# A change to a kernel

A Trainium2 kernel in raw Bass. Each change is traced through the code before it is run; then its result is given, and at the end why.

## The inputs

The reference program's inputs, by name, type and shape:

~~~text
x: float32 [32, 256, 128]
adj: float32 [32, 256, 256]
L0_gnn_w_se: float32 [3, 128]
L0_gnn_b_se: float32 [3]
L0_gnn_conv1_w: float32 [128, 128, 1]
L0_gnn_bn1_g: float32 [128]
L0_gnn_bn1_b: float32 [128]
L0_gnn_bn1_m: float32 [128]
L0_gnn_bn1_v: float32 [128]
L0_gnn_conv2_w: float32 [128, 128, 17]
L0_gnn_bn2_g: float32 [128]
L0_gnn_bn2_b: float32 [128]
L0_gnn_bn2_m: float32 [128]
L0_gnn_bn2_v: float32 [128]
L0_gnn_w_msg: float32 [128, 128]
L0_gnn_b_msg: float32 [128]
L0_gnn_w_ih: float32 [384, 256]
L0_gnn_b_ih: float32 [384]
L0_gnn_w_hh: float32 [384, 128]
L0_gnn_b_hh: float32 [384]
~~~

## The kernel

This version passes the check below. Parts that the changes do not touch are left out, as marked.

~~~python
from contextlib import ExitStack
import numpy as np
import concourse.bass as bass
from concourse import mybir
ALU = mybir.AluOpType
ACT = mybir.ActivationFunctionType
F32 = mybir.dt.float32
F32R = mybir.dt.float32r
P = 128
B = 32
N = 256
TAPS = 17
PAD = 8
EPS = 1e-5
GB = 8
NG = B // GB
C = GB * N
PH = 4
NI = N // PH
J = (N + 2 * PAD) // PH
JP = PAD // PH
CH = 512
NC = C // CH
MB = N // P
NB = CH // P
TG = TAPS // 4
SL = GB * J
QS = SL // NC
KIND = 16
Q = GB // 4
MW = P + 4
D2, D3, H3, F0, F1, F2, F3, E1, E3 = range(9)
NS = 9
S01, S02, S13, S23, S0123 = range(4, 9)
NSUM = 5
PRODUCTS = [
    (H3, S0123, True), (D2, S02, True), (D3, S13, False),
    (E1, S01, True), (F0, 0, True), (F1, 1, False),
    (E3, S23, False), (F2, 2, False), (F3, 3, False),
]
NP = len(PRODUCTS)
G1, G2, B1, B2, M1, M2, V1, V2, BIR, BIZ, BHR, BHZ, BHN, BIN = range(14)
KNM = 14
NPAR = 15
ISD1, ISD2, SC1, SC2, SH1, SH2, TM1, TM2, BR, BZ, BH, NSC2 = range(12)
NVEC = 12
W1, HHR, HHZ, HHN, ICR, ICZ, ICN, IMR, IMZ, IMN = range(10)
NW = 10
NF = 2
WARM = 14
SQH, SQL = 12, 13
def build(nc, xt_d, xn_d, adj_d, first_d, wsm_d, wcv_d, idn_d, bmsg_d, out_d):
    with ExitStack() as ctx:
        def sb(name, shape, dt=F32):
            return ctx.enter_context(nc.sbuf_tensor(name, shape, dt))
        def sem(name):
            return ctx.enter_context(nc.semaphore(name))
        x = sb("x", [P, C])
        xr = sb("xr", [P, 4, CH])
        xs, r = xr[:, 0:2, :], xr[:, 2:4, :]
        x_hi, x_lo = sb("x_hi", [P, C], F32R), sb("x_lo", [P, C], F32R)
        xn = sb("xn", [P, C // P, P])
        adj = sb("adj", [P, 2, 2, MB, N])
        H = sb("H", [P, PH, SL])
        EF = sb("EF", [P, 2, 10, QS])
# ... lines 66 to 69 left out
        w_hi, w_lo = w_hl[:, 0], w_hl[:, 1]
        first = sb("first", [P, P + MW + NPAR])
        w_first, wm, cst = first[:, 0:P], first[:, P:P + MW], first[:, P + MW:]
# ... lines 73 to 76 left out
        S = sb("S", [P, Q, MB, 4, 4])
        sq3, sq, sqn = sb("sq3", [P, MB * 4, 3]), sb("sq", [P, MB * 4, 1]), sb("sqn", [P, MB * 4, 1])
        U = sb("U", [P, 2, MB, 4, 32], F32R)
        LR = sb("LR", [P, 2, N], F32R)
# ... lines 81 to 84 left out
        A = [z[:, 0], r[:, 0], z[:, 1], r[:, 1]]
# ... lines 86 to 104 left out
        bank = [ctx.enter_context(nc.psum_tensor(f"bank{i}", [P, CH], F32)) for i in range(8)]
        conv1_bank = bank[0]
# ... lines 107 to 114 left out
        conv1_first_bank = [bank[0], bank[2], bank[3], bank[4]]
        lr_first_bank = [bank[5], bank[0]]
        msg_first_bank = [bank[1], bank[0], bank[2], bank[3]]
        x_loaded = [sem(f"x_loaded{k}") for k in range(NC)]
        xs_loaded = [sem(f"xs_loaded{s}") for s in range(2)]
# ... lines 120 to 123 left out
        first_loaded, gatesw_loaded = sem("first_loaded"), sem("gatesw_loaded")
        warm_ready = sem("warm_ready")
        pconst_ready, eps_added, pool_step = sem("pconst_ready"), sem("eps_added"), sem("pool_step")
        vec_ready, setup_step = sem("vec_ready"), sem("setup_step")
        whi_ready, small_ready, gatesw_ready = sem("whi_ready"), sem("small_ready"), sem("gatesw_ready")
        tapsum_ready, cwhi_ready, cw_ready = sem("tapsum_ready"), sem("cwhi_ready"), sem("cw_ready")
        xhi_ready, x_ready = sem("xhi_ready"), sem("x_ready")
        conv1_done, h_ready = sem("conv1_done"), sem("h_ready")
# ... lines 132 to 137 left out
        h3hi_ready, h3_ready = sem("h3hi_ready"), sem("h3_ready")
# ... lines 139 to 153 left out
        block = ctx.enter_context(nc.Block())
        def chunk(t, k):
            return t[:, k * CH:(k + 1) * CH]
        def nodes(t, b, mb):
            return t[:, b * N + mb * P:b * N + (mb + 1) * P]
        def both_blocks(bank):
            return bank[:, 0:MB * MW].rearrange("p (m c) -> p m c", m=MB)
        def part(t, s, k):
            return t[:, s, k * QS:(k + 1) * QS]
        def phase(t, c):
            return t[:, :].rearrange("p (b c i) -> p c b i", b=GB, c=PH)[:, c]
        def inner(c):
            return H[:, c, :].rearrange("p (b j) -> p b j", b=GB)[:, :, JP:JP + NI]
        def grid(t):
            return t.rearrange("p (b i) -> p b i", b=GB)
        def odd_e(k):
            return EF[:, k % 2, 0:4, :].rearrange("p (a two) j -> p a two j", two=2)[:, :, 1, :]
        def f32(ap):
            return ap.bitcast(F32)
        @block.sync
        def _(sp):
            def load_x(g, k):
                sp.dma_start(chunk(x, k), xt_d[g, :, k * CH:(k + 1) * CH]).then_inc(x_loaded[k], 16)
            def load_xs(g, k):
                sp.dma_start(xs[:, k % 2], xt_d[g, :, k * CH:(k + 1) * CH]).then_inc(xs_loaded[k % 2], 16)
            def load_xn(g, k):
                sp.dma_start(xn[:, NB * k:NB * k + NB, :],
                             xn_d[g, :, NB * k:NB * k + NB, :]).then_inc(xn_loaded[k], 16)
            def load_adj(g, pair):
                sp.dma_start(adj[:, pair % 2], adj_d[g, pair]).then_inc(adj_loaded[pair % 2], 16)
            def store(g, k):
                sp.wait_ge(out_ready, 4 * g + k + 1)
                sp.dma_start(out_d[g, :, NB * k:NB * k + NB, :],
                             xn[:, NB * k:NB * k + NB, :]).then_inc(out_stored[k], 16)
            def store_last(g):
                def rows(a, b):
                    return out_d[g, :, a:b, :], xn[:, a:b, :]
                sp.wait_ge(out_ready, 4 * g + 1)
                sp.dma_start(*rows(0, NB)).then_inc(out_stored[0], 16)
                for k in (1, 2):
                    sp.wait_ge(act_out_ready, k)
                    sp.dma_start(*rows(NB * k, NB * k + NB)).then_inc(out_stored[k], 16)
                k = NC - 1
                sp.wait_ge(out_ready, 4 * g + 2)
                sp.dma_start(*rows(NB * k, NB * k + 2)).then_inc(out_stored[k], 16)
                sp.wait_ge(act_out_ready, 3)
                sp.dma_start(*rows(NB * k + 2, NB * k + NB)).then_inc(out_stored[k], 16)
            def load_adj_late(g, pair):
                sp.wait_ge(a_ready, 8 * g + 2 * pair - 2)
                load_adj(g, pair)
            sp.dma_start(first[:, :], first_d[:, :]).then_inc(first_loaded, 16)
            sp.dma_start(bmsg, bmsg_d[:, :]).then_inc(bias_loaded, 16)
            sp.dma_start(taps[:, :, :], wcv_d[:, 0:TAPS - 1, :]).then_inc(taps_loaded, 16)
# ... lines 207 to 249 left out
            with sp.Fori(0, NG - 2) as g:
                group(g, True)
            group(NG - 2, False)
            store_last(NG - 1)
            for k in range(NC):
                sp.wait_ge(out_stored[k], 16 * NG + (16 if k == NC - 1 else 0))
        @block.tensor
        def _(pe):
            def mm(out, lhs, rhs, start=False, stop=False):
                return nc.tensor.matmul(out, lhs, rhs, start=start, stop=stop, skip_group_check=True)
            def three(out, w_h, w_l, v_h, v_l, start, stop):
                mm(out, w_h, v_h, start=start)
                mm(out, w_h, v_l)
                return mm(out, w_l, v_h, stop=stop)
            def conv1(g, k, first=False):
                pe.wait_ge(x_ready, 4 * g + k + 1)
                if k >= 1 and not first:
                    pe.wait_ge(h_ready, 4 * g + k)
                out = conv1_first_bank[k] if first else conv1_bank
                three(out[:, :], w_hi[:, W1, :], w_lo[:, W1, :], chunk(x_hi, k), chunk(x_lo, k),
                      True, True).then_inc(conv1_done, 1)
            def messages(g, b, first=False):
                if first and b >= 4:
                    pe.wait_ge(msg_ready, b - 3)
                elif first and b >= 1:
                    pe.wait_ge(h_ready, b)
                elif b >= 2:
                    pe.wait_ge(msg_ready, 8 * g + b - 1)
                out, k = both_blocks(msg_first_bank[b % 4] if first else msg_bank[b % 2]), b // 2
                src = xr[:, k] if first else xs[:, k % 2]
                rows = bmsg_r[:, :].rearrange("p (o d) -> p o d", o=1).broadcast_to([P, MB, MW])
                mm(out, ones_r[:, :], rows, start=True)
                for mb in range(MB):
                    at = (b % 2) * N + mb * P
                    last = mm(out[:, mb], src[:, at:at + P], wm[:, :], stop=(mb == MB - 1))
                last.then_inc(msg_done, 1)
            def turn_rows(g, q, first=False):
                pe.wait_ge(rows_ready, 2 * g + q + 1)
                out = (lr_first_bank if first else lr_bank)[q]
                for i in range(2):
                    for mb in range(MB):
                        last = nc.tensor.transpose(out[:, i * N + mb * P:i * N + (mb + 1) * P],
                                                   f32(U[:, i, mb]).rearrange("p b k -> p (b k)"), idn[:, :])
                last.then_inc(lr_done, 1)
            def distances(g, q, first=False):
                pe.wait_ge(lr_ready, 2 * g + q + 1)
                if q == 1:
# ... lines 297 to 306 left out
            def gather(g, b, first):
                pair = b // 2
                pe.wait_ge(a_ready, 8 * g + b + 1)
                if b == 0:
                    pe.wait_ge(lr_ready, 2 * g + (1 if first else 2))
                elif b == 2:
                    if first:
# ... lines 314 to 375 left out
            def mix_stage(g, first):
                for n in range(NP):
                    conv2(g, n, first)
                    if first:
                        first_between(n)
                    elif n == 0:
                        turn(g - 1, NC - 1, False)
                        pe.wait_ge(z_ready, 4 * g)
                        pe.wait_ge(hn_ready, 4 * g)
                        pe.wait_ge(narg_ready, 4 * g)
                        distances(g, 0)
                        pe.wait_ge(msg_ready, 8 * g + 7)
                        turn_rows(g, 1)
                    if n == 3 and not first:
                        distances(g, 1)
                    if n >= 1 and not first:
                        gather(g, n - 1, first)
            def gates(g, k, last):
                xk, mk, ck = ((chunk(a, k), chunk(b, k)) for a, b in ((x_hi, x_lo), (m_hi, m_lo), (c_hi, c_lo)))
                def part(out, w, v, start=False, stop=False):
                    return three(out[:, :], w_hi[:, w, :], w_lo[:, w, :], v[0], v[1], start, stop)
                if k >= 1:
# ... lines 398 to 428 left out
            def turn(g, k, last):
                pe.wait_ge(f_ready, 4 * g + k + 1)
                if k == 2 and not last:
                    pe.wait_ge(lr_ready, 2 * g + 3)
                elif k in (1, 2):
                    pe.wait_ge(y_ready, 4 * g + k)
                elif k == NC - 1 and not last:
                    pe.wait_ge(h_ready, 4 * g + 8)
                for j in range(NB):
                    turned = nc.tensor.transpose(turn_bank[k][:, j * P:(j + 1) * P],
                                                 r[:, k % 2, j * P:(j + 1) * P], idn[:, :])
                turned.then_inc(turn_done, 1)
            def gates_final(g):
                k = NC - 1
                xk, mk, ck = ((chunk(a, k), chunk(b, k)) for a, b in ((x_hi, x_lo), (m_hi, m_lo), (c_hi, c_lo)))
                def part(out, w, v, start=False, stop=False):
                    return three(out[:, :], w_hi[:, w, :], w_lo[:, w, :], v[0], v[1], start, stop)
                pe.wait_ge(r_ready, 4 * g + k)
# ... lines 447 to 459 left out
            def turn_final(g):
                k = NC - 1
                for h in range(2):
                    pe.wait_ge(f_ready, 4 * g + k + 1 + h)
                    for j in range(2 * h, 2 * h + 2):
                        turned = nc.tensor.transpose(turn_final_bank[h][:, j * P:(j + 1) * P],
                                                     r[:, k % 2, j * P:(j + 1) * P], idn[:, :])
                    turned.then_inc(turn_done, 1)
            def gru_stage(g, last):
                for k in range(NC):
                    if last and k == NC - 1:
                        gates_final(g)
                        turn_final(g)
                    else:
                        gates(g, k, last)
                        if k >= 1:
                            turn(g, k - 1, last)
                    if not last:
                        messages(g + 1, 2 * k)
                        messages(g + 1, 2 * k + 1)
            def warm(n):
                for _ in range(n):
                    mm(bank[7][:, :], ones_r[:, :], ones_r[:, :].rearrange("p (o d) -> p o d", o=1).broadcast_to([P, 4, P]),
                       start=True, stop=True)
            pe.wait_ge(warm_ready, 2)
            warm(WARM)
            pe.wait_ge(small_ready, 1)
            for k in range(NC):
                conv1(0, k, True)
            pe.wait_ge(small_ready, 2)
            for b in range(4):
                messages(0, b, True)
            mix_stage(0, True)
            pe.wait_ge(gatesw_ready, 1)
            with pe.Fori(0, NG - 1) as g:
                gru_stage(g, False)
                mix_stage(g + 1, False)
            gru_stage(NG - 1, True)
        @block.scalar
        def _(act):
            def v(c):
                return vec[:, c:c + 1]
            def split_x(g, k, first):
                if first:
                    act.wait_ge(xs_loaded[min(k, 1)], 16)
                    src = xr[:, k]
                else:
                    act.wait_ge(xs_loaded[k % 2], 32 * g + 16 * (k // 2))
                    src = xs[:, k % 2]
                    act.wait_ge(gx_done, 4 * g + k - 3)
                nc.scalar.activation(chunk(x_hi, k), src, ACT.Copy).then_inc(xhi_ready, 1)
            def relu1(g, k, first=False):
                act.wait_ge(conv1_done, 4 * g + k + 1)
                src = (conv1_first_bank[k] if first else conv1_bank)[:, :].rearrange("p (b c i) -> p b c i", b=2, c=PH)
                dst = H[:, :, :].rearrange("p c (b j) -> p b c j", b=GB)[:, 2 * k:2 * k + 2, :, JP:JP + NI]
                nc.scalar.activation(dst, src, ACT.Relu, bias=v(SH1), scale=v(SC1)).then_inc(h_ready, 1)
            def message(g, b, first=False):
                act.wait_ge(msg_done, 8 * g + b + 1)
                out = both_blocks(msg_first_bank[b % 4] if first else msg_bank[b % 2])
                nc.scalar.activation(msg[:, b], out[:, :, 0:P], ACT.Relu)
                nc.scalar.activation(S[:, b // 4, :, b % 4, :], out[:, :, P:MW], ACT.Copy).then_inc(msg_ready, 1)
            def operands(g, q, first=False):
                act.wait_ge(lr_done, 2 * g + q + 1)
                if q == 1:
                    act.wait_ge(dist_done, 8 * g + 4)
                src = (lr_first_bank if first else lr_bank)[q]
                nc.scalar.activation(LR[:, :, :], src[:, :].rearrange("p (i n) -> p i n", i=2),
                                     ACT.Copy).then_inc(lr_ready, 1)
            def weights(g, b):
                act.wait_ge(dist_done, 8 * g + b + 1)
                if b >= 4:
                    act.wait_ge(nmp_done, 8 * g + b - 3)
                nc.scalar.activation(A[b % 4], dist_bank[b % 4][:, :], ACT.Exp).then_inc(exp_ready, 1)
            def sums_hi(g, pair):
                act.wait_ge(nmp_done, 8 * g + 2 * pair + 2)
                nc.scalar.activation(chunk(m_hi, pair), nmp_bank[pair % 2][:, :], ACT.Copy).then_inc(mhi_ready, 1)
            def h3_hi(g, k):
                act.wait_ge(h_ready, 4 * g + k + 1)
                nc.scalar.activation(part(V_hi, H3, k), part(H, 3, k), ACT.Copy).then_inc(h3hi_ready, 1)
            def d_hi(g, k):
                act.wait_ge(d_ready, 4 * g + k + 1)
                nc.scalar.activation(V_hi[:, D2:D3 + 1, k * QS:(k + 1) * QS], EF[:, k % 2, 8:10, :],
                                     ACT.Copy).then_inc(vahi_ready, 1)
            def slot_high(slot, src, done, n):
                act.wait_ge(done, n)
                nc.scalar.activation(V_hi[:, slot, :], src, ACT.Copy).then_inc(slot_hi, 1)
            def late_hi(g, k):
                act.wait_ge(ef_ready, 4 * g + k - 3)
                nc.scalar.activation(V_hi[:, F0:F3 + 1, k * QS:(k + 1) * QS], EF[:, k % 2, 4:8, :], ACT.Copy)
                nc.scalar.activation(V_hi[:, E1:E3 + 1, k * QS:(k + 1) * QS], odd_e(k), ACT.Copy).then_inc(vbhi_ready, 1)
            def shared(g, j, first):
                act.wait_ge(conv2_done, NP * g + 3 * j + 1)
                if j == 2:
                    act.wait_ge(prod_used, 6 * g + 2)
                if first and j == 0:
                    act.wait_ge(cw_ready, 2)
                src, dst = conv2_bank[(3 * j) % 2][:, :], (S_first if first else S_later)[j]
                nc.scalar.activation(dst, src, ACT.Identity,
                                     bias=(v(SH2) if j == 0 else 0.0), scale=v(SC2)).then_inc(s_ready, 1)
            def relu2(g, c):
                act.wait_ge(t_ready, 4 * g + c + 1)
                nc.scalar.activation(phase(c_hi, c), inner(c), ACT.Relu).then_inc(chi_ready, 1)
            def mix_stage(g, first):
                if first:
                    slot_high(E1, E_all[:, 1], elow_ready, 1)
                    shared(g, 0, first)
                    slot_high(F0, F_one, slot_diff, 1)
                    operands(0, 0, True)
                    tap_hi(0)
                    tap_hi(1)
                    act.wait_ge(hhr_ready, 1)
                    weights(g, 0)
                    weights(g, 1)
                    slot_high(F1, F_one, slot_diff, 2)
                    weights(g, 2)
                    weights(g, 3)
                    sum_hi(3)
                    slot_high(E3, E_all[:, 3], ehigh_ready, 1)
                    shared(g, 1, first)
                    operands(g, 1, True)
                    tap_hi(2)
                    slot_high(F2, F_one, slot_diff, 3)
                    tap_hi(3)
                    weights(g, 4)
                    sums_hi(g, 0)
                    weights(g, 5)
                    slot_high(F3, F_one, slot_diff, 4)
                    sums_hi(g, 1)
                else:
                    late_hi(g, 2)
                    weights(g, 0)
                    weights(g, 1)
                    late_hi(g, 3)
                    shared(g, 0, first)
                    operands(g, 1)
                    weights(g, 2)
                    weights(g, 3)
                    sums_hi(g, 0)
                    shared(g, 1, first)
                    weights(g, 4)
                    sums_hi(g, 1)
                    weights(g, 5)
                relu2(g, 0)
                weights(g, 6)
                shared(g, 2, first)
                relu2(g, 1)
                weights(g, 7)
                if first:
                    gates_hi()
                sums_hi(g, 2)
                relu2(g, 2)
                sums_hi(g, 3)
                relu2(g, 3)
            def normalise(g, k, js=range(NB)):
                act.wait_ge(shift_ready, k)
                for j in js:
                    n = NB * k + j
                    last = nc.scalar.activation(xn[:, n, :], xn[:, n, :], ACT.Identity, bias=shift[:, k, j:j + 1],
                                                scale=rstd[:, n:n + 1])
                last.then_inc(act_out_ready, 1)
            def gru_stage(g, last):
                for k in range(NC):
                    final = last and k == NC - 1
                    if not last:
                        split_x(g + 1, k, False)
                        if k == NC - 1:
                            operands(g + 1, 0)
                    act.wait_ge(rhn_done, 4 * g + k + 1)
                    nc.scalar.activation(r[:, k % 2, :], r_bank[:, :], ACT.Tanh, bias=v(BR), scale=0.5).then_inc(r_ready, 1)
                    nc.scalar.activation(hn[:, k % 2, :], hn_bank[:, :], ACT.Identity, bias=v(BH),
                                         scale=0.5).then_inc(hn_ready, 1)
                    if not last and k in (1, 2):
                        late_hi(g + 1, k - 1)
                    if not last:
                        relu1(g + 1, k)
                        h3_hi(g + 1, k)
                    if not final:
                        act.wait_ge(z_done, 4 * g + k + 1)
                        nc.scalar.activation(z[:, k % 2, :], z_bank[:, :], ACT.Tanh, bias=v(BZ),
                                             scale=0.5).then_inc(z_ready, 1)
                    act.wait_ge(narg_ready, 4 * g + k + 1)
                    nc.scalar.activation(hn[:, k % 2, :], hn[:, k % 2, :], ACT.Tanh,
                                         bias=cst[:, BIN:BIN + 1]).then_inc(n_ready, 1)
                    if not last:
                        message(g + 1, 2 * k)
                        d_hi(g + 1, k)
                        message(g + 1, 2 * k + 1)
                    if final:
                        act.wait_ge(z_done, 4 * g + k + 1)
                        for h in range(2):
                            half = slice(h * N, (h + 1) * N)
                            nc.scalar.activation(z[:, k % 2, half], z_bank[:, half], ACT.Tanh, bias=v(BZ),
                                                 scale=0.5).then_inc(z_ready, 1)
                        normalise(g, 1)
                        normalise(g, 2)
                        normalise(g, 3, (2, 3))
            act.dma_start(xr[:, 0], xt_d[0, :, 0:CH]).then_inc(xs_loaded[0], 16)
            rest = xr[:, 1:4, :].rearrange("p k n -> p (k n)")
            act.dma_start(rest, xt_d[0, :, CH:]).then_inc(xs_loaded[1], 16)
            act.wait_ge(first_loaded, 16)
            nc.scalar.activation(w_hi[:, 0, :], w_first, ACT.Copy).then_inc(whi_ready, 1)
            split_x(0, 0, True)
            split_x(0, 1, True)
            sums = cw_hi[:, TAPS:, :].rearrange("p (s g) o -> p s g o", g=TG)
            def sum_hi(s):
                nc.scalar.activation(sums[:, s], tapsum[s], ACT.Copy).then_inc(cwhi_ready, 1)
            def tap_hi(f):
                dst, src = (t[:, 0:TAPS - 1, :].rearrange("p (g k) o -> p g k o", k=4)[:, :, f] for t in (cw_hi, taps))
                nc.scalar.activation(dst, src, ACT.Copy).then_inc(cwhi_ready, 1)
            def gates_hi():
                act.wait_ge(gatesw_loaded, 16)
                nc.scalar.activation(w_hi[:, NF:, :], w_rest.rearrange("p (a b) -> p a b", b=P),
                                     ACT.Copy).then_inc(whi_ready, 1)
            act.wait_ge(bn1_ready, 1)
            relu1(0, 0, True)
            h3_hi(0, 0)
            for k in (1, 2, 3):
                relu1(0, k, True)
            act.wait_ge(tapsum_ready, 1)
            sum_hi(4)
            nc.scalar.activation(cw_hi[:, TAPS - 1:TAPS, :], last_tap, ACT.Copy).then_inc(cwhi_ready, 1)
            for k in (1, 2, 3):
                h3_hi(0, k)
            message(0, 0, True)
            message(0, 1, True)
            act.wait_ge(tapsum_ready, 2)
            sum_hi(1)
            d_hi(0, 0)
            d_hi(0, 1)
            message(0, 2, True)
            message(0, 3, True)
            sum_hi(0)
            d_hi(0, 2)
            d_hi(0, 3)
            act.wait_ge(tapsum_ready, 3)
            sum_hi(2)
            act.wait_ge(hhr_loaded, 16)
            nc.scalar.activation(w_hi[:, 1, :], w_hhr, ACT.Copy).then_inc(whi_ready, 1)
            for b in range(4, 8):
                message(0, b, True)
# ... lines 700 to 706 left out
        def _(pool):
            def rsqrt(dst, src, eps, n):
                shape = [P, dst.shape[1]]
                nc.gpsimd.tensor_tensor(dst, src, eps.broadcast_to(shape), ALU.add).then_inc(eps_added, 1)
                pool.wait_ge(eps_added, n)
                return nc.gpsimd.tensor_tensor(dst, dst, pconst[:, 2:3].broadcast_to(shape), ALU.pow)
            def pair(t, c):
                return t[:, c:c + 2]
            steps = [0]
            def step(dst, a, b, op):
                nc.gpsimd.tensor_tensor(dst, a, b, op).then_inc(pool_step, 1)
                steps[0] += 1
                pool.wait_ge(pool_step, steps[0])
            for c, value in enumerate((EPS, 4.0 * EPS, -0.5, 0.5, -1.0)):
                nc.gpsimd.memset(pconst[:, c:c + 1], value).then_inc(pconst_ready, 1)
            pool.wait_ge(pconst_ready, 5)
            pool.wait_ge(first_loaded, 16)
            rsqrt(pair(vec, ISD1), pair(cst, V1), pconst[:, 0:1], 1).then_inc(eps_added, 1)
            pool.wait_ge(eps_added, 2)
# ... lines 726 to 733 left out
            def chunk_rstd(g, k):
                pool.wait_ge(mv_ready, 4 * g + k + 1)
                rsqrt(rstd[:, NB * k:NB * k + NB], mv[:, NB * k:NB * k + NB, 1], pconst[:, 1:2],
                      4 * g + k + 3).then_inc(rstd_ready, 1)
# ... lines 738 to 743 left out
        def _(dve):
            steps = [0]
            def step(ins):
                steps[0] += 1
                ins.then_inc(setup_step, 1)
                dve.wait_ge(setup_step, steps[0])
            def v(c):
                return vec[:, c:c + 1]
            def con(c, n=P):
                return cst[0:n, c:c + 1]
            TT, TS, STT = nc.vector.tensor_tensor, nc.vector.tensor_scalar, nc.vector.scalar_tensor_tensor
            def setup_small():
                rows = H[:, :, :].rearrange("p c (b j) -> p (c b) j", b=GB)
                nc.vector.memset(f32(ones_r[:, :]), 0.0).then_inc(warm_ready, 1)
                dve.wait_ge(warm_ready, 1)
                nc.vector.memset(f32(ones_r[0:2, :]), 1.0).then_inc(warm_ready, 1)
                nc.vector.memset(rows[:, :, 0:JP], 0.0)
                nc.vector.memset(rows[:, :, JP + NI:J], 0.0)
                nc.vector.memset(f32(U[:, :, :, :, :]), 0.0)
                step(nc.vector.memset(f32(bmsg_r[:, :]), 0.0))
                nc.vector.memset(f32(U[:, 0, :, :, SQH + 2:SQL + 3]), 1.0)
                step(nc.vector.memset(f32(U[:, 1, :, :, SQH:SQL + 1]), 1.0))
                dve.wait_ge(whi_ready, 1)
                TT(w_lo[:, 0, :], w_first, f32(w_hi[:, 0, :]), ALU.subtract).then_inc(small_ready, 1)
            def setup_messages():
                dve.wait_ge(bias_loaded, 16)
                step(nc.vector.tensor_copy(bmsg_r[0:2, :], bmsg))
                dve.wait_ge(first_loaded, 16)
                STT(bmsg_r[0:2, :], f32(bmsg_r[0:2, :]), con(KNM, 2), bmsg, ALU.mult,
                    ALU.add).then_inc(small_ready, 1)
            def setup_bias():
                dve.wait_ge(vec_ready, 1)
                step(TS(v(NSC2), v(SC2), -1.0, None, ALU.mult))
            def setup_sum(i, a, b):
                t = taps[:, :, :].rearrange("p (g k) o -> p g k o", k=4)
                return TT(tapsum[i], t[:, :, a, :], t[:, :, b, :], ALU.add)
            def setup_hhr_lo():
                dve.wait_ge(whi_ready, 2)
                TT(w_lo[:, 1, :], w_hhr, f32(w_hi[:, 1, :]), ALU.subtract).then_inc(hhr_ready, 1)
            def setup_gates_lo():
                dve.wait_ge(whi_ready, 3)
                TT(w_lo[:, NF:, :], w_rest.rearrange("p (a b) -> p a b", b=P), f32(w_hi[:, NF:, :]),
                   ALU.subtract).then_inc(gatesw_ready, 1)
            lo_sums, hi_sums = (c[:, TAPS:, :].rearrange("p (s g) o -> p s g o", g=TG) for c in (cw_lo, cw_hi))
            def setup_sum_lo(s, n):
                dve.wait_ge(cwhi_ready, n)
                return TT(lo_sums[:, s], tapsum[s], f32(hi_sums[:, s]), ALU.subtract)
            def setup_last_tap_lo(n):
                dve.wait_ge(cwhi_ready, n)
                return TT(cw_lo[:, TAPS - 1:TAPS, :], last_tap, f32(cw_hi[:, TAPS - 1:TAPS, :]),
                          ALU.subtract)
            def setup_tap_lo(f, n):
                dve.wait_ge(cwhi_ready, n)
                dst, src, hi = (t[:, 0:TAPS - 1, :].rearrange("p (g k) o -> p g k o", k=4)[:, :, f]
                                for t in (cw_lo, taps, cw_hi))
                return TT(dst, src, f32(hi), ALU.subtract)
            def split_x(g, k, first):
                if not (first and k >= 2):
                    dve.wait_ge(xhi_ready, 4 * g + k + (1 if first else -1))
                src = xr[:, k] if first else xs[:, k % 2]
                TT(chunk(x_lo, k), src, f32(chunk(x_hi, k)), ALU.subtract).then_inc(x_ready, 1)
            def shifted(a, n, q):
                flat = H[:, :, :].rearrange("p a b -> p (a b)")
                at = a * SL + q * QS + 1
                return flat[:, at:at + n * SL].rearrange("p (a b) -> p a b", a=n)[:, :, 0:QS]
            def early_differences(g, k):
                dve.wait_ge(h_ready, 4 * g + k + 1)
                TT(EF[:, k % 2, 8, :], part(H, 2, k), part(H, 3, k), ALU.subtract)
                TT(EF[:, k % 2, 9, :], part(H, 3, k), shifted(0, 1, k)[:, 0], ALU.subtract).then_inc(d_ready, 1)
            def h3_lo(g, k):
                dve.wait_ge(h3hi_ready, 4 * g + k + 1)
                TT(part(V_lo, H3, k), part(H, 3, k), f32(part(V_hi, H3, k)), ALU.subtract).then_inc(h3_ready, 1)
            def d_lo(g, k):
                cols = slice(k * QS, (k + 1) * QS)
                dve.wait_ge(vahi_ready, 4 * g + k + 1)
                TT(V_lo[:, D2:D3 + 1, cols], EF[:, k % 2, 8:10, :], f32(V_hi[:, D2:D3 + 1, cols]),
                   ALU.subtract).then_inc(va_ready, 1)
            def slots_e_low():
                TT(E_all[:, 0:2], H[:, 0:2, :], H[:, 2:4, :], ALU.subtract).then_inc(elow_ready, 1)
            def slots_e_high():
                flat = H[:, :, :].rearrange("p a b -> p (a b)")
                TT(E_all[:, 2:4], H[:, 2:4, :], flat[:, 1:2 * SL + 1].rearrange("p (a b) -> p a b", a=2),
                   ALU.subtract).then_inc(ehigh_ready, 1)
            def slot_f(c, used):
                if c < 2:
                    dve.wait_ge(*((elow_ready, 1), (ehigh_ready, 1))[c])
                if used:
                    dve.wait_ge(slot_lo, used)
                nxt = E_all[:, c + 1] if c < 3 else ef[:, 1:SL + 1]
                TT(F_one, E_all[:, c], nxt, ALU.subtract).then_inc(slot_diff, 1)
            def slot_low(slot, src, n):
                dve.wait_ge(slot_hi, n)
                TT(V_lo[:, slot, :], src, f32(V_hi[:, slot, :]), ALU.subtract).then_inc(slot_lo, 1)
            def late_differences_e(g, k):
                cols = slice(k * QS, (k + 1) * QS)
                TT(EF[:, k % 2, 0:2, :], H[:, 0:2, cols], H[:, 2:4, cols], ALU.subtract)
                TT(EF[:, k % 2, 2:4, :], H[:, 2:4, cols], shifted(0, 2, k), ALU.subtract).then_inc(e_ready, 1)
            def late_differences_f(g, k):
                dve.wait_ge(e_ready, 4 * g + k - 3)
                first_e = EF[:, k % 2, :, :].rearrange("p a b -> p (a b)")[:, 1:QS + 1]
                TT(EF[:, k % 2, 7, :], EF[:, k % 2, 3, :], first_e, ALU.subtract)
                TT(EF[:, k % 2, 4:7, :], EF[:, k % 2, 0:3, :], EF[:, k % 2, 1:4, :], ALU.subtract).then_inc(ef_ready, 1)
            def late_lo(g, k):
                cols = slice(k * QS, (k + 1) * QS)
                dve.wait_ge(vbhi_ready, 4 * g + k - 3)
                TT(V_lo[:, F0:F3 + 1, cols], EF[:, k % 2, 4:8, :], f32(V_hi[:, F0:F3 + 1, cols]), ALU.subtract)
                TT(V_lo[:, E1:E3 + 1, cols], odd_e(k), f32(V_hi[:, E1:E3 + 1, cols]),
                   ALU.subtract).then_inc(vb_ready, 1)
            def rows(g, q, first=False):
                dve.wait_ge(msg_ready, 8 * g + 4 * q + 4)
                if not first or q == 1:
# ... lines 855 to 876 left out
            def mask(g, b):
                if b % 2 == 0:
                    dve.wait_ge(adj_loaded[b // 2 % 2], 32 * g + 16 * (b // 4) + 16)
                dve.wait_ge(exp_ready, 8 * g + b + 1)
                TT(A[b % 4], A[b % 4], adj[:, b // 2 % 2, b % 2].rearrange("p m n -> p (m n)"),
                   ALU.mult).then_inc(a_ready, 1)
            def sums_lo(g, pair):
                dve.wait_ge(mhi_ready, 4 * g + pair + 1)
                TT(chunk(m_lo, pair), nmp_bank[pair % 2][:, :], f32(chunk(m_hi, pair)),
                   ALU.subtract).then_inc(m_ready, 1)
            def product(g, j, side, first):
                n = 3 * j + 1 + side
                dve.wait_ge(s_ready, 3 * g + j + 1)
                dve.wait_ge(conv2_done, NP * g + n + 1)
                if j == 0 and side == 0 and not first:
                    dve.wait_ge(vb_ready, 4 * g)
                P1 = P1_first if first else P1_later
                dst = grid(P1[:, side, :]) if j == 0 else inner(2 * (j - 1) + side)
                src, shr = conv2_bank[n % 2][:, :], (S_first if first else S_later)[j]
                STT(dst, grid(src), v(NSC2 if side else SC2), grid(shr), ALU.mult, ALU.add).then_inc(prod_used, 1)
            def conv_sum(g, c, first):
                j, side = 1 + c // 2, c % 2
                t, p1 = inner(c), grid((P1_first if first else P1_later)[:, side, :])
                dve.wait_ge(prod_used, 6 * g + 2 * j + side + 1)
                if c < 2:
                    TT(t, p1, t, ALU.add).then_inc(t_step, 1)
                    dve.wait_ge(t_step, 4 * g + 2 * c + 1)
                    TT(t, t, phase(x, c), ALU.add).then_inc(t_ready, 1)
                    TT(p1, p1, phase(x, c + 2), ALU.add).then_inc(t_step, 1)
                else:
                    dve.wait_ge(t_step, 4 * g + 2 * (c - 2) + 2)
                    TT(t, p1, t, ALU.subtract).then_inc(t_ready, 1)
            def conv_lo(g, c):
                dve.wait_ge(chi_ready, 4 * g + c + 1)
                STT(phase(c_lo, c), inner(c), 0.0, f32(phase(c_hi, c)), ALU.max, ALU.subtract).then_inc(c_ready, 1)
            def node_rows(k):
                return xn[:, NB * k:NB * k + NB, :]
            def residual(g, k):
                dve.wait_ge(turn_done, 4 * g + k + 1)
                dve.wait_ge(xn_loaded[k], 16 * g + 16)
                STT(node_rows(k), node_rows(k), 4.0, turn_bank[k][:, :].rearrange("p (a d) -> p a d", a=NB), ALU.mult,
                    ALU.add).then_inc(y_ready, 1)
            def norm_stats(g, k):
                dve.wait_ge(y_ready, 4 * g + k + 1)
                for j in range(NB):
                    last = nc.vector.bn_stats(stats[:, NB * k + j, :], node_rows(k)[:, j, :])
                last.then_inc(stats_ready, 1)
            def norm_mean(k):
                for j in range(NB * k, NB * k + NB):
                    last = nc.vector.bn_aggr(mv[:, j, :], stats[:, j, :])
                last.then_inc(mv_ready, 1)
            def normalise(g, k, js=range(NB)):
                dve.wait_ge(rstd_ready, 4 * g + k + 1)
                for j in js:
                    y, n = node_rows(k)[:, j, :], NB * k + j
                    last = TS(y, y, mv[:, n, 0:1], rstd[:, n:n + 1], ALU.subtract, ALU.mult)
                last.then_inc(out_ready, 1)
            def norm_shift(g, k):
                at = slice(NB * k, NB * k + NB)
                dve.wait_ge(rstd_ready, 4 * g + k + 1)
                STT(shift[:, k, :], mv[:, at, 0], -1.0, rstd[:, at], ALU.mult, ALU.mult).then_inc(shift_ready, 1)
            def final_chunk(g):
# ... lines 939 to 949 left out
                dve.wait_ge(n_ready, 4 * g + k + 1)
                TT(rk, chunk(x, k), hk, ALU.subtract).then_inc(diff_ready, 1)
                dve.wait_ge(stats_ready, 4 * g + k)
                norm_mean(k - 1)
# ... lines 954 to 958 left out
                for h in range(2):
# ... lines 960 to 963 left out
                    src = turn_final_bank[h][:, h * N:(h + 1) * N].rearrange("p (a d) -> p a d", a=2)
                    STT(rows, rows, 4.0, src, ALU.mult, ALU.add).then_inc(y_ready, 1)
                norm_shift(g, k - 1)
                for h in range(2):
# ... lines 968 to 975 left out
            def mix_stage(g, prev):
                def norm(what, *args):
                    if prev is not None:
                        what(*args)
                def stats_done(k):
                    norm(lambda: dve.wait_ge(stats_ready, 4 * prev + k + 1))
                first = prev is None
                def late_differences(k):
                    late_differences_e(g, k)
                    late_differences_f(g, k)
# ... lines 986 to 1041 left out
                for k in range(NC):
                    dve.wait_ge(x_loaded[k], 16 * g + 16)
                conv_sum(g, 0, first)
                norm(normalise, prev, 2)
                sums_lo(g, 1)
                product(g, 1, 1, first)
                mask(g, 5)
                if first:
                    slot_low(F3, F_one, 6)
                    setup_tap_lo(3, 10).then_inc(cw_ready, 1)
                conv_sum(g, 1, first)
                conv_lo(g, 0)
                mask(g, 6)
                norm(normalise, prev, 3)
                sums_lo(g, 2)
                conv_lo(g, 1)
                product(g, 2, 0, first)
                mask(g, 7)
                if first:
                    setup_gates_lo()
                conv_sum(g, 2, first)
                conv_lo(g, 2)
                product(g, 2, 1, first)
                conv_sum(g, 3, first)
                sums_lo(g, 3)
                conv_lo(g, 3)
            def gru_stage(g, last):
                for k in range(NC):
                    if last and k == NC - 1:
                        final_chunk(g)
                        continue
                    rk, zk, hk = r[:, k % 2, :], z[:, k % 2, :], hn[:, k % 2, :]
                    if last and k == 2:
                        normalise(g, 0)
                    if not last and k == 0:
                        split_x(g + 1, 0, False)
                    if not last and k == 2:
                        rows(g + 1, 0)
                    dve.wait_ge(r_ready, 4 * g + k + 1)
                    dve.wait_ge(hn_ready, 4 * g + k + 1)
                    STT(hk, rk, 1.0, hk, ALU.add, ALU.mult).then_inc(gated_ready, 1)
                    if not last and k in (1, 2):
                        late_lo(g + 1, k - 1)
                    if not last and k == NC - 1:
                        early_differences(g + 1, k)
                        h3_lo(g + 1, k)
                    dve.wait_ge(gated_ready, 4 * g + k + 1)
                    dve.wait_ge(in_done, 4 * g + k + 1)
                    TT(hk, hk, in_bank[:, :], ALU.add).then_inc(narg_ready, 1)
                    if k >= 1:
                        residual(g, k - 1)
                    if not last and k < NC - 1:
                        early_differences(g + 1, k)
                        h3_lo(g + 1, k)
                    dve.wait_ge(n_ready, 4 * g + k + 1)
                    TT(rk, chunk(x, k), hk, ALU.subtract).then_inc(diff_ready, 1)
                    if not last and k < 2:
                        late_differences_e(g + 1, k)
                    dve.wait_ge(diff_ready, 4 * g + k + 1)
                    dve.wait_ge(z_ready, 4 * g + k + 1)
                    STT(rk, zk, -1.0, rk, ALU.add, ALU.mult).then_inc(f_ready, 1)
                    if last and k >= 1:
                        norm_stats(g, k - 1)
                        dve.wait_ge(stats_ready, 4 * g + k)
                        norm_mean(k - 1)
                    if not last:
                        if k < 2:
                            late_differences_f(g + 1, k)
                        if k < NC - 1:
                            split_x(g + 1, k + 1, False)
                        d_lo(g + 1, k)
            setup_small()
            split_x(0, 0, True)
            dve.wait_ge(xs_loaded[1], 16)
            for k in (2, 3):
                step(nc.vector.tensor_copy(chunk(x_hi, k), xr[:, k]))
            for k in (1, 2, 3):
                split_x(0, k, True)
            setup_messages()
            h3_lo(0, 0)
            dve.wait_ge(taps_loaded, 32)
            setup_sum(0, 0, 1)
            step(setup_sum(3, 2, 3))
            TT(tapsum[4], tapsum[0], tapsum[3], ALU.add).then_inc(tapsum_ready, 1)
            setup_sum(1, 0, 2).then_inc(tapsum_ready, 1)
            setup_sum_lo(4, 1)
            setup_last_tap_lo(2).then_inc(cw_ready, 1)
            for k in (1, 2, 3):
                h3_lo(0, k)
            for k in (0, 1):
                early_differences(0, k)
            setup_bias()
            setup_sum_lo(1, 3).then_inc(cw_ready, 1)
            for k in (0, 1):
                d_lo(0, k)
            for k in (2, 3):
                dve.wait_ge(va_ready, k - 1)
                early_differences(0, k)
            setup_sum(2, 1, 3).then_inc(tapsum_ready, 1)
            for k in (2, 3):
                d_lo(0, k)
            setup_sum_lo(2, 5).then_inc(cw_ready, 1)
            dve.wait_ge(va_ready, NC)
# ... lines 1145 to 1150 left out
def constants():
    negate = np.zeros((P, 1), np.float32)
    negate[1, 0] = -1
    return negate, np.eye(P, dtype=np.float32)
def kernel(**inputs):
# ... lines 1156 to 1184 left out
    drams = [nc.dram_tensor(k, v.shape, F32, kind="ExternalInput").ap() for k, v in arrays.items()]
    out = nc.dram_tensor("out_dram", (NG, P, C // P, P), F32, kind="ExternalOutput").ap()
# ... lines 1187 to 1191 left out
~~~

## The check

Each version is built for the chip and then run in the instruction-level simulator with its race detector on. The run must end, and the outputs must be finite and agree with the reference within bounds. A version can fail by a data race, a semaphore race, a deadlock, NaN or inf, wrong values, a read of memory that it has not written, or a refusal by the build. The simulator fills memory that was never written with NaN and refuses most reads of bytes that still belong to an earlier tile. The race detector takes semaphore waits and drains, with what follows from them, as order. Queue order serves between TensorE's matmuls and transposes, except in the row-tile case below; on another engine it does not order a compute instruction's write after an earlier compute instruction's read, whatever the distance. It also counts as data races, when nothing orders them, two engines on one PSUM bank and 32-partition quadrant, reads included; two matmuls from different row tiles of one tiling mode into one bank and quadrant; and two Pool instructions in which different Q7 cores both read or both write the same 16 partitions, the cores being counted from each operand's start partition. A wait on an engine's compute instruction covers its earlier compute instructions. Most reads of SBUF or PSUM bytes last written under another tensor's name are refused, padding included.

## Change 1, to the kernel above

~~~diff
--- before.py
+++ after.py
@@ -47,7 +47,7 @@
 W1, HHR, HHZ, HHN, ICR, ICZ, ICN, IMR, IMZ, IMN = range(10)
 NW = 10
 NF = 2
-WARM = 14
+WARM = 10, 4
 SQH, SQL = 12, 13
 def build(nc, xt_d, xn_d, adj_d, first_d, wsm_d, wcv_d, idn_d, bmsg_d, out_d):
     with ExitStack() as ctx:
@@ -261,12 +261,14 @@
                 mm(out, w_h, v_h, start=start)
                 mm(out, w_h, v_l)
                 return mm(out, w_l, v_h, stop=stop)
-            def conv1(g, k, first=False):
+            def conv1_first(k):
+                pe.wait_ge(xs_loaded[min(k, 1)], 16)
+                mm(conv1_first_bank[k][:, :], w_first, xr[:, k], start=True, stop=True).then_inc(conv1_done, 1)
+            def conv1(g, k):
                 pe.wait_ge(x_ready, 4 * g + k + 1)
-                if k >= 1 and not first:
+                if k >= 1:
                     pe.wait_ge(h_ready, 4 * g + k)
-                out = conv1_first_bank[k] if first else conv1_bank
-                three(out[:, :], w_hi[:, W1, :], w_lo[:, W1, :], chunk(x_hi, k), chunk(x_lo, k),
+                three(conv1_bank[:, :], w_hi[:, W1, :], w_lo[:, W1, :], chunk(x_hi, k), chunk(x_lo, k),
                       True, True).then_inc(conv1_done, 1)
             def messages(g, b, first=False):
                 if first and b >= 4:
@@ -482,15 +484,18 @@
                     mm(bank[7][:, :], ones_r[:, :], ones_r[:, :].rearrange("p (o d) -> p o d", o=1).broadcast_to([P, 4, P]),
                        start=True, stop=True)
             pe.wait_ge(warm_ready, 2)
-            warm(WARM)
-            pe.wait_ge(small_ready, 1)
-            for k in range(NC):
-                conv1(0, k, True)
+            warm(WARM[0])
+            pe.wait_ge(first_loaded, 16)
+            conv1_first(0)
+            warm(WARM[1])
+            for k in (1, 2, 3):
+                conv1_first(k)
             pe.wait_ge(small_ready, 2)
             for b in range(4):
                 messages(0, b, True)
             mix_stage(0, True)
             pe.wait_ge(gatesw_ready, 1)
+            pe.wait_ge(x_ready, NC)
             with pe.Fori(0, NG - 1) as g:
                 gru_stage(g, False)
                 mix_stage(g + 1, False)
@@ -501,8 +506,8 @@
                 return vec[:, c:c + 1]
             def split_x(g, k, first):
                 if first:
-                    act.wait_ge(xs_loaded[min(k, 1)], 16)
-                    src = xr[:, k]
+                    act.wait_ge(x_loaded[k], 16)
+                    src = chunk(x, k)
                 else:
                     act.wait_ge(xs_loaded[k % 2], 32 * g + 16 * (k // 2))
                     src = xs[:, k % 2]
@@ -600,9 +605,15 @@
                     sums_hi(g, 1)
                     weights(g, 5)
                 relu2(g, 0)
+                if first:
+                    split_x(0, 0, True)
+                    split_x(0, 1, True)
                 weights(g, 6)
                 shared(g, 2, first)
                 relu2(g, 1)
+                if first:
+                    split_x(0, 2, True)
+                    split_x(0, 3, True)
                 weights(g, 7)
                 if first:
                     gates_hi()
@@ -658,8 +669,6 @@
             act.dma_start(rest, xt_d[0, :, CH:]).then_inc(xs_loaded[1], 16)
             act.wait_ge(first_loaded, 16)
             nc.scalar.activation(w_hi[:, 0, :], w_first, ACT.Copy).then_inc(whi_ready, 1)
-            split_x(0, 0, True)
-            split_x(0, 1, True)
             sums = cw_hi[:, TAPS:, :].rearrange("p (s g) o -> p s g o", g=TG)
             def sum_hi(s):
                 nc.scalar.activation(sums[:, s], tapsum[s], ACT.Copy).then_inc(cwhi_ready, 1)
@@ -675,11 +684,10 @@
             h3_hi(0, 0)
             for k in (1, 2, 3):
                 relu1(0, k, True)
+                h3_hi(0, k)
             act.wait_ge(tapsum_ready, 1)
             sum_hi(4)
             nc.scalar.activation(cw_hi[:, TAPS - 1:TAPS, :], last_tap, ACT.Copy).then_inc(cwhi_ready, 1)
-            for k in (1, 2, 3):
-                h3_hi(0, k)
             message(0, 0, True)
             message(0, 1, True)
             act.wait_ge(tapsum_ready, 2)
@@ -798,9 +806,8 @@
                                 for t in (cw_lo, taps, cw_hi))
                 return TT(dst, src, f32(hi), ALU.subtract)
             def split_x(g, k, first):
-                if not (first and k >= 2):
-                    dve.wait_ge(xhi_ready, 4 * g + k + (1 if first else -1))
-                src = xr[:, k] if first else xs[:, k % 2]
+                dve.wait_ge(xhi_ready, 4 * g + k + 1)
+                src = chunk(x, k) if first else xs[:, k % 2]
                 TT(chunk(x_lo, k), src, f32(chunk(x_hi, k)), ALU.subtract).then_inc(x_ready, 1)
             def shifted(a, n, q):
                 flat = H[:, :, :].rearrange("p a b -> p (a b)")
@@ -1051,10 +1058,16 @@
                     setup_tap_lo(3, 10).then_inc(cw_ready, 1)
                 conv_sum(g, 1, first)
                 conv_lo(g, 0)
+                if first:
+                    split_x(0, 0, True)
+                    split_x(0, 1, True)
                 mask(g, 6)
                 norm(normalise, prev, 3)
                 sums_lo(g, 2)
                 conv_lo(g, 1)
+                if first:
+                    split_x(0, 2, True)
+                    split_x(0, 3, True)
                 product(g, 2, 0, first)
                 mask(g, 7)
                 if first:
@@ -1111,25 +1124,20 @@
                             split_x(g + 1, k + 1, False)
                         d_lo(g + 1, k)
             setup_small()
-            split_x(0, 0, True)
-            dve.wait_ge(xs_loaded[1], 16)
-            for k in (2, 3):
-                step(nc.vector.tensor_copy(chunk(x_hi, k), xr[:, k]))
-            for k in (1, 2, 3):
-                split_x(0, k, True)
             setup_messages()
             h3_lo(0, 0)
             dve.wait_ge(taps_loaded, 32)
             setup_sum(0, 0, 1)
             step(setup_sum(3, 2, 3))
             TT(tapsum[4], tapsum[0], tapsum[3], ALU.add).then_inc(tapsum_ready, 1)
+            for k in (1, 2):
+                h3_lo(0, k)
             setup_sum(1, 0, 2).then_inc(tapsum_ready, 1)
+            for k in (0, 1):
+                early_differences(0, k)
+            h3_lo(0, 3)
             setup_sum_lo(4, 1)
             setup_last_tap_lo(2).then_inc(cw_ready, 1)
-            for k in (1, 2, 3):
-                h3_lo(0, k)
-            for k in (0, 1):
-                early_differences(0, k)
             setup_bias()
             setup_sum_lo(1, 3).then_inc(cw_ready, 1)
             for k in (0, 1):
~~~

### Trace

1. The hunks, in order.
 - `WARM = 10, 4`: a tuple of warm-up counts, for matmuls into `bank[7]`.
 - `conv1_first(k)`: one fp32 matmul of `w_first` and `xr[:, k]` into `conv1_first_bank[k]` (banks 0, 2, 3, 4). It waits on `xs_loaded[min(k, 1)]` and increments `conv1_done`. `conv1` loses its first form.
 - PE start: `small_ready` 1 and the `x_ready` waits go; `first_loaded` comes in; `x_ready, NC` now precedes the loop.
 - ACT `split_x` first form: reads `chunk(x, k)` after `x_loaded[k]`.
 - ACT `mix_stage`: four first splits after `relu2` 0 and 1.
 - ACT start: two early splits removed, and `h3_hi(0, k)` moved up beside `relu1(0, k, True)`.
 - DVE `split_x`: waits `xhi_ready` at `4 * g + k + 1`.
 - DVE `mix_stage`: four first splits.
 - DVE start: early splits and copies removed; `h3_lo` and `early_differences` reordered.

2. Operands of `conv1_first`. `w_first` is `first[:, 0:P]`, 128 columns of fp32, and `xr[:, k]` is 512 fp32 columns. The output is 512 fp32, exactly one 2 KiB bank. `first_loaded` 16 covers the weights. `xs_loaded[0]` 16 covers k = 0 and `xs_loaded[1]` 16 covers k = 1, 2, 3, which the single `rest` DMA fills. Warm-up stays in bank 7, so the banks do not meet.

3. `xhi_ready` counts. Before, ACT gave 2 in group 0, since chunks 2 and 3 came from DVE copies; hence the old `- 1`. Now ACT gives 4. For g = 0, k = 0 the wait is 1; for g = 0, k = 3 it is 4; for g = 1, k = 0 it is 5; for g = 3, k = 3 it is 16. These agree. `x_ready` still gets 4 per group, so `4 * g + k + 1` in `conv1` holds.

4. Can the moved splits deadlock? ACT after `relu2(0, 0)` waits only on `x_loaded[0]` and `[1]`, which DVE has already awaited before `conv_sum(g, 0, first)`. DVE runs `conv_lo(g, 0)` (needs `chi_ready` 1), then splits 0 and 1 (`xhi_ready` 1 and 2). Both arrive without anything later from DVE. Then `mask(g, 6)` needs `weights(g, 6)`, next on ACT. Splits 2 and 3 follow `relu2(g, 1)` on ACT, and `conv_lo(g, 1)` on DVE. No cycle appears in the printed lines. The SP waits at lines 207 to 249 are left out.

5. Is `x_hi` read before it is filled? The printed first reader is `gates`, after `pe.wait_ge(x_ready, NC)`; `first_between` is left out and nothing is claimed of it. A later overwrite of `x` by the next group's load is an SP matter whose lines are left out. The printed readers of `x` in the GRU stage follow the gates, which follow `x_ready`.

6. `xr` reuse. `weights(0, 1)` writes `r[:, 0]`, which is `xr[:, 2]`. ACT has by then waited `msg_done` 8 in `message(0, 7, True)`, and the PE's `conv1_first` reads precede those messages. That settles the overwrite.

7. Waits that went with the removed blocks. PE lost `small_ready` 1 and `x_ready` 1 to 4 before conv1. Both semaphores are incremented by DVE after this part of `setup_small`:
 - `memset(f32(ones_r[:, :]), 0.0)` gives `warm_ready` 1;
 - `memset(f32(ones_r[0:2, :]), 1.0)` gives `warm_ready` 2;
 - then `nc.vector.memset(rows[:, :, 0:JP], 0.0)` and `nc.vector.memset(rows[:, :, JP + NI:J], 0.0)`, the padding of `H`;
 - then `U`, `bmsg_r`, and finally `small_ready` 1.
 The two `H` memsets carry no increment. They were covered only by a later DVE increment.

8. Who reads that padding first? J = 272 / 4 = 68, JP = 2, NI = 64, SL = 544, QS = 136. `relu1` writes columns `JP:JP + NI`, that is 2 to 65 of each 68. `h3_hi(0, 0)` reads `part(H, 3, 0)`, which is `H[:, 3, 0:136]`: two full batches of 68, with columns 0, 1, 66, 67, 68, 69, 134 and 135 from the DVE memsets. So ACT reads bytes DVE wrote, and some wait must order them.

9. The old path: the memsets, then `small_ready` 1 and `x_ready` 1, then PE conv1, `conv1_done`, `relu1`, `h3_hi`. In the new path ACT's waits before `h3_hi(0, 0)` are:
 - `first_loaded` 16, from an SP DMA issued with no wait shown before it;
 - `bn1_ready` 1;
 - `conv1_done` 1, in `relu1`;
 - `h_ready` 1, ACT's own increment.
 Behind `conv1_done` 1 stand PE's `warm_ready` 2, `first_loaded` and `xs_loaded[0]`. `warm_ready` 2 is incremented before the padding memsets are issued, so it covers only the two `ones_r` memsets.

10. Could `bn1_ready` close it? Its increment is not printed. The name and the use (`v(SH1)`, `v(SC1)` from `vec`) point to Pool's start, whose printed waits are `pconst_ready`, `first_loaded` and its own `eps_added`; none comes from DVE. Lines 726 to 733 are left out, so a DVE wait there cannot be excluded, but no printed line supplies one. ACT's first printed wait on DVE after this is `act.wait_ge(tapsum_ready, 1)`, and the diff moves all four `h3_hi` before it. `h3_hi(0, 0)` stood before it already, but then the PE path ordered it.

11. Does elapsed time help? In practice the memsets likely end well before the DMAs land, so values may be right. The Trainium skill's overview says the engines run in parallel and synchronise only through semaphores. The detector takes waits as order, not time. A write by DVE and a read by ACT of the same `H` bytes are left unordered.

12. The DVE reorder: `h3_lo` runs k = 0, 1, 2, 3 in order, with `early_differences` 0 and 1 between. `h3hi_ready` 2 to 4 come from ACT before any wait on `tapsum_ready` 2, so no cycle arises. `setup_sum_lo(4, 1)` still finds `cwhi_ready` 1.

13. Weighing: counts, banks and progress hold in the printed lines. The fault met first is `h3_hi(0, 0)` reading the padding of `H` with nothing ordering it after the DVE memsets, because `small_ready` 1 left the PE path. A data race is expected; the remaining doubt is the unseen source of `bn1_ready`.

Verdict before the run: it fails with a data race (chance of passing: 10 in 100).

### Result

The version failed with a data race.

~~~text
RaceCondition: Single-core race (core 0)
READ(H) without proper synchronization with prior op WRITE(H) which is DVE instruction #3, but this READ is only synchronized with DVE instructions through #2.
Prior Instruction I-1640 : DVE Memset out=[dt.float32@H_set:[[2176, 128], [68, 32], [1, 2]]] mode=Const constant=0 
Current Instruction I-1160 : ACT Activation wait:S[h_ready]>=1 out=[dt.float32r@V_hi_set+1088:[[4896, 128], [1, 136]]] in=[dt.float32@H_set+1632:[[2176, 128], [1, 136]], 0, 1, 0] func=ActivationFunctionType.Copy  update:S[h3hi_ready]++1
~~~

## Trying a fix

Steps 7 to 10 found this fault. The current ACT read is `h3_hi(0, 0)`, H+1632 bytes, 136 columns; the prior write is the first padding memset, DVE #3. `warm_ready` 2 reaches only #2, so ACT needs `small_ready` 1.

~~~diff
--- before.py
+++ after.py
@@ -682,4 +682,5 @@
             act.wait_ge(bn1_ready, 1)
             relu1(0, 0, True)
+            act.wait_ge(small_ready, 1)
             h3_hi(0, 0)
             for k in (1, 2, 3):
~~~

`small_ready` 1 follows both `H` memsets and two `setup_step` waits, so it covers them for every later ACT read. It needs only `whi_ready` 1, which ACT gives earlier: no cycle. The second increment of `small_ready` follows a `setup_step` wait that covers the first, so the count is safe. Remaining doubt lies with left-out SP waits and aliases around the moved splits, which the first fault may have hidden. Chance of passing: 82 in 100.

The patched version passed the check.

The run confirms that the wait closes the race and that the first fault hid no second one that the check finds; the patched version was not run on a chip. It cures the fault with a real wait. It gives up overlap of `h3_hi(0, 0)` with five DVE instructions after the padding memsets; `setup_step` 1 would also serve, so "needs" is too strong. "H+1632 bytes" is false: 1632 counts fp32 elements, 3 × 544, where the row step is 2176.

## Why change 1 failed

The rule comes from the check: a wait on an engine's compute instruction covers that instruction and its earlier compute instructions, nothing later. Before the change, PE's waits on `small_ready` 1 and `x_ready` carried the padding's order to ACT through `conv1_done`.

The Trainium skill's overview calls unsynchronised concurrent access a real hazard, so a chip could read stale padding into `V_hi`. The failing version was not run on a chip.

The trace in hindsight. The forecast was right; step 9 decided it.

A false phrase stands in step 10: "the diff moves all four `h3_hi` before it". The diff moves three, k = 1, 2, 3; `h3_hi(0, 0)` already stood before `tapsum_ready` 1, as that step's next sentence concedes. Step 5 also errs in naming `gates` the printed first reader of `x_hi`: DVE's `split_x` reads it earlier, after its own `xhi_ready` wait, so the step's conclusion is not hurt.

Step 10's doubt about `bn1_ready`, resting on left-out lines, is settled: the message shows that it carries no order past DVE #2. Step 11's remark on elapsed time was a guess and stays not run. The patched version keeps the rest of the change and passed, so the check met no second fault there. The trace named no second fault.

To carry over. When a change removes a wait from one engine's path, list every read and write of the producing engine that this wait covered, unincremented padding memsets included, and find what now orders each conflicting access further along the chain.
